# A change to a kernel

A Trainium2 kernel in raw Bass. Each change is traced through the code before it is run; then its result is given, and at the end why.

## The inputs

From the reference program:

~~~python
kernel_name = 'mk_xattn_ffn_d1_seqx_r8_259e78'
~~~

The reference program's inputs, by name, type and shape:

~~~text
x: float32 [4, 512, 128]
ctx_1024: float32 [4, 32, 128]
L0_xattn_Wq: float32 [128, 128]
L0_xattn_Wkv: float32 [128, 256]
L0_xattn_Wout: float32 [128, 128]
L0_xattn_bout: float32 [128]
L0_ffn_slot_query: float32 [1, 16, 128]
L0_ffn_d_Wq: float32 [128, 128]
L0_ffn_d_Wk: float32 [128, 128]
L0_ffn_d_Wv: float32 [128, 128]
L0_ffn_d_Wo: float32 [128, 128]
L0_ffn_d_bq: float32 [128]
L0_ffn_d_bk: float32 [128]
L0_ffn_d_bv: float32 [128]
L0_ffn_d_bo: float32 [128]
L0_ffn_c_Wq: float32 [128, 128]
L0_ffn_c_Wk: float32 [128, 128]
L0_ffn_c_Wv: float32 [128, 128]
L0_ffn_c_Wo: float32 [128, 128]
L0_ffn_c_bq: float32 [128]
L0_ffn_c_bk: float32 [128]
L0_ffn_c_bv: float32 [128]
L0_ffn_c_bo: float32 [128]
L0_ffn_e_ln_g: float32 [16, 128]
L0_ffn_e_ln_b: float32 [16, 128]
L0_ffn_e_W1: float32 [16, 128, 512]
L0_ffn_e_b1: float32 [16, 512]
L0_ffn_e_Wg: float32 [16, 128, 512]
L0_ffn_e_bg: float32 [16, 512]
L0_ffn_e_W2: float32 [16, 512, 128]
L0_ffn_e_b2: float32 [16, 128]
~~~

## The kernel

This version passes the check below. Parts that the changes do not touch are left out, as marked.

~~~python
from contextlib import ExitStack
import concourse.bass as bass
from concourse import mybir
F32 = mybir.dt.float32
BF16 = mybir.dt.bfloat16
ALU = mybir.AluOpType
ACT = mybir.ActivationFunctionType
AX = mybir.AxisListType
P = 128
B = 4
T = 512
NT = T // P
D = 128
H = 16
DH = D // H
MEM = 32
KEYS = MEM + T
S = 16
F = 512
FC = F // P
EPS = 1e-5
SCALE = DH ** -0.5
BIG = -1.0e30
HG = 4
NGB = H // HG
NGROUPS = B * NGB
LEAD = 2
TICKS = 14
UNITS = 11
Q_TERMS = [0, 0, 1, 1, 2, 0]
K_TERMS = [0, 1, 0, 1, 0, 2]
SHIFT_ROW = 2 * DH * len(Q_TERMS)
SLOTS = NGROUPS + 2
A_STATS, A_RSTD, A_NORM, A_T, A_Q, A_SPLITQ, A_K, A_SPLITK, A_V, A_VM = 0, 2, 4, 6, 8, 9, 10, 11, 25, 26
SLOT_QUERY_SLOT, SLOT_QUERY_TICK = 1, 6
SHIFT_TICK = 2
(P_TOK, P_ATT, P_OUT, P_STATS, P_RSTD, P_NORM, P_T, P_KD, P_VD, P_SD, P_QC, P_PT, P_PV, P_SUM) = (
    0, 4, 5, 6, 7, 8, 9, 10, 11, 12, 14, 15, 17, 19)
def projection_step(slot, tick):
    b = (slot + 1) // NGB + 1
    return (b, (slot + 1) % NGB * TICKS + tick) if slot >= -1 and b < B else (None, -1)
def finish_step(slot, tick):
    at = slot - NGB - 1
    return (at // NGB, at % NGB * TICKS + tick) if at >= 0 and at // NGB < B - 1 else (None, -1)
PROJ_USES = {A_T: "xnT", A_Q: "q", A_K: "k", A_V: "v", A_VM: "vmem"}
def count_uses():
    first = ["ctxT", "kmem"] + [(0, n) for n in PROJ_USES.values()]
    second = []
    for slot in range(-LEAD, SLOTS):
        for tick in range(TICKS):
            if tick == SHIFT_TICK and -LEAD <= slot - 1 and slot - 1 + LEAD < NGROUPS:
                first.append(("shift", slot - 1 + LEAD))
            if (slot, tick) == (SLOT_QUERY_SLOT, SLOT_QUERY_TICK):
                first += ["slotT", "slotq"]
            b, n = projection_step(slot, tick)
            if n in PROJ_USES:
                first.append((b, PROJ_USES[n]))
            b, n = finish_step(slot, tick)
            second += finish_uses(b, n)
    for n in range(P_SUM + 1):
        second += finish_uses(B - 1, n)
    return {n: i for i, n in enumerate(first)}, {n: i for i, n in enumerate(second)}
def finish_uses(b, n):
    if P_TOK <= n < P_TOK + NT:
        return [(b, "tok", n - P_TOK)]
    if n in (P_PT, P_PT + 1):
        return [(b, "pT", n - P_PT)]
    if n in (P_PV, P_PV + 1):
        return [(b, "pv", n - P_PV)]
    if n in (P_SD, P_SD + 1):
        return [(b, "sd", n - P_SD)]
    one = {P_ATT: "att", P_OUT: "out", P_T: "xn2T", P_QC: "qc", P_KD: "kd", P_VD: "vd", P_SUM: "sum"}
    return [(b, one[n])] if n in one else []
AREA0, AREA1 = count_uses()
CAUSAL_MADE = 6
CONSTS_MADE = CAUSAL_MADE + 7 + P // S
def program(nc, i, out):
    with ExitStack() as ctx:
        def sb(name, shape, dt=F32):
            return ctx.enter_context(nc.sbuf_tensor(name, shape, dt))
        def ps(name, shape, dt=F32):
            return ctx.enter_context(nc.psum_tensor(name, shape, dt))
        def sem(name):
            return ctx.enter_context(nc.semaphore(name))
# ... lines 85 to 129 left out
        qp = sb("qp", [P, 3, T], BF16)
        kp = sb("kp", [P, 3, KEYS], BF16)
        kmem = sb("kmem", [P, 3, B * MEM], BF16)
        res = sb("res", [P, T])
        resk = sb("resk", [P, T])
# ... lines 135 to 139 left out
        tailmax = [sb(f"tailmax{n}", [P, 2, 2]) for n in range(2)]
# ... lines 141 to 151 left out
        vd = sb("vd", [P, NT, D])
# ... lines 153 to 157 left out
        pd = sb("pd", [P, 2, T])
        pdT = sb("pdT", [P, 2, T])
# ... lines 160 to 221 left out
        NQ_DMA = [16 * (len(Q_TERMS) + (b >= 2)) for b in range(B)]
        ROWS_DMA = 16 * 6
        LATE_DMA = 16 * 12
        NK_DMA = 16 * (2 * len(K_TERMS))
        def wait_area(eng, sem_drained, n):
            if n:
                eng.wait_ge(sem_drained, n)
        def unit_of_scores(group, k):
            if k < 2:
                return 0, [2 * k, 2 * k + 1]
            return (k - 2) // 4 + 1, [(k - 2) % 4]
        def scores_cols(tile):
            return min(MEM + P * (tile + 1), 512)
        finish_banks = [area1, *score_bank, *scoreT_bank]
        bank_of, previous, last_in = {}, {}, {}
# ... lines 237 to 292 left out
            def shift_rows(group):
                sp.wait_ge(area0_drained, AREA0[("shift", group)] + 1)
                b, gl = divmod(group, NGB)
                sp.dma_start(q_stack[b % 2][SHIFT_ROW:SHIFT_ROW + 4, 2 * gl:2 * gl + 2, :],
                             shiftT[group % 2][:, :]).then_inc(shift_in[group % 2], 16)
# ... lines 298 to 358 left out
        def _(pool):
# ... lines 360 to 368 left out
            def rstd_of(n, done_stats, v, mvs, r, s_v, s_r):
                pool.wait_ge(done_stats, n + 1)
                nc.gpsimd.tensor_scalar(v, mvs, EPS, None, ALU.add).then_inc(s_v, 1)
                pool.wait_ge(s_v, n + 1)
                nc.gpsimd.tensor_tensor(r, v, mhalf[:, :], ALU.pow).then_inc(s_r, 1)
            def cut(n, parts, left, s_stacked):
                pool.wait_ge(res_done, n + 1)
                if s_stacked is not None:
                    pool.wait_ge(s_stacked[0], s_stacked[1])
                nc.gpsimd.tensor_copy(parts[1], left).then_inc(q_second, 1)
                pool.wait_ge(q_second, n + 1)
                nc.gpsimd.tensor_tensor(parts[2], left, parts[1], ALU.subtract).then_inc(q_third, 1)
            def cut_q(b):
                cut(2 * b, (None, qp[:, 1, :], qp[:, 2, :]), res[:, :],
                    (q_stacked[b - 1], NQ_DMA[b - 1]) if b else None)
            def cut_k(b):
                stacked = (k_stacked[b - 1], NK_DMA) if b else None
                cut(2 * b + 1, (None, kp[:, 1, MEM:], kp[:, 2, MEM:]), resk[:, :], stacked)
                pool.wait_ge(kmem_part, 3)
                nc.gpsimd.tensor_copy(kp[:, :, 0:MEM], kmem[:, :, MEM * b:MEM * (b + 1)]).then_inc(mem_copied, 1)
# ... lines 389 to 397 left out
            def add_row(n, b, row, normalised):
                pool.wait_ge(normalised, b + 1)
                xb = x[:, b, :, :]
                nc.gpsimd.tensor_tensor(xb, xb, row[:, :].unsqueeze(1).broadcast_to([P, NT, D]),
                                        ALU.add).then_inc(n, 1)
# ... lines 403 to 432 left out
            for slot in range(-LEAD, SLOTS):
                for tick in range(TICKS):
# ... lines 435 to 439 left out
                    if (slot, tick) == (NGB, 0):
                        pool.wait_ge(rows_in, ROWS_DMA)
                        nc.gpsimd.tensor_tensor(slot_rows[:, :], slot_rows[:, :], dbo_row[:, :],
                                                ALU.add).then_inc(o_pool, 1)
                    b, n = projection_step(slot, tick)
                    if n == A_RSTD:
                        rstd_of(b, stats_done, vare[:, :], mv[:, :, 1], rstd[:, :], vare_done, rstd_done)
                    if n == A_SPLITQ:
                        cut_q(b)
                    if n == A_SPLITK + 2:
                        add_row(x_b, b, bout_row, norm_done)
                    if n == A_SPLITK:
                        cut_k(b)
                    b, n = finish_step(slot, tick)
                    if n == P_RSTD:
                        rstd_of(b, stats2_done, vare2[:, :], mv2[:, :, 1], rstd2[:, :], vare2_done, rstd2_done)
# ... lines 456 to 480 left out
        def _(act):
# ... lines 482 to 492 left out
            def slot_queries():
                act.wait_ge(area0_filled, AREA0["slotT"] + 1)
                nc.scalar.activation(slotsT[:, :], area0[:, 0:S], ACT.Copy).then_inc(area0_drained, 1)
                act.wait_ge(area0_filled, AREA0["slotq"] + 1)
                nc.scalar.activation(qdT[:, :], area0[:, 0:S], ACT.Identity,
                                     bias=db["q"][:, 0:1]).then_inc(area0_drained, 1)
            def project(b, step):
                if step == A_T:
                    act.wait_ge(area0_filled, AREA0[(b, "xnT")] + 1)
                    nc.scalar.activation(xnT[:, :], area0[:, :], ACT.Copy).then_inc(area0_drained, 1)
                if step == A_Q:
                    act.wait_ge(area0_filled, AREA0[(b, "q")] + 1)
                    if b:
                        act.wait_ge(q_stacked[b - 1], NQ_DMA[b - 1])
                    nc.scalar.activation(qp[:, 0, :], area0[:, :], ACT.Copy).then_inc(q_first, 1)
                if step == A_K:
                    act.wait_ge(area0_filled, AREA0[(b, "k")] + 1)
                    if b:
                        act.wait_ge(k_stacked[b - 1], NK_DMA)
                    nc.scalar.activation(kp[:, 0, MEM:], area0[:, :], ACT.Copy).then_inc(k_first, 1)
                if step == A_V:
                    act.wait_ge(area0_filled, AREA0[(b, "v")] + 1)
                    if b < 2:
                        act.wait_ge(consts, (2, 4)[b])
                    if b >= 2:
                        act.wait_ge(pv_done, NGB * (b - 1))
                    nc.scalar.activation(v_aug[b % 2][:, :, :, 0:DH],
                                         area0[:, :].rearrange("p (t h d) -> p t h d", t=NT, d=DH),
                                         ACT.Copy).then_inc(area0_drained, 1)
            def finish(b, n):
                uses = finish_uses(b, n)
                if uses:
                    act_waits, bank = AREA1[uses[0]] + 1, bank_of[uses[0]]
                if n == P_ATT:
                    act.wait_ge(area1_filled, act_waits)
                    nc.scalar.activation(attT[:, :], bank[:, :], ACT.Copy).then_inc(attT_done, 1)
                if n == P_T:
                    act.wait_ge(area1_filled, act_waits)
                    nc.scalar.activation(xn2T[:, :], bank[:, :], ACT.Copy).then_inc(xn2T_done, 1)
                if n == P_QC:
                    act.wait_ge(area1_filled, act_waits)
                    nc.scalar.activation(qcT[:, b, :], bank[:, :], ACT.Identity,
                                         bias=cb["q"][:, 0:1]).then_inc(qc_done, 1)
                if n == P_KD:
                    act.wait_ge(area1_filled, act_waits)
                    nc.scalar.activation(kdT[:, :], bank[:, :], ACT.Identity,
                                         bias=db["k"][:, 0:1]).then_inc(kdT_done, 1)
                if n == P_VD:
                    act.wait_ge(area1_filled, act_waits)
                    nc.scalar.activation(vd[:, :, :].rearrange("p t d -> p (t d)"), bank[:, :],
                                         ACT.Copy).then_inc(vd_done, 1)
                if n in (P_SD, P_SD + 1):
                    c = n - P_SD
                    act.wait_ge(sd_chain, 2 * (2 * b + c + 1))
                    nc.scalar.activation(pd[:, c, :], bank[:, :], ACT.Exp, bias=sd_max[:, c:c + 1], scale=SCALE,
                                         accum_out=sd_sum[:, c:c + 1]).then_inc(sd_exp, 1)
                if n in (P_PT, P_PT + 1):
                    act.wait_ge(area1_filled, act_waits)
                    nc.scalar.activation(pdT[:, n - P_PT, :], bank[:, :], ACT.Copy).then_inc(pdT_done, 1)
            def exp_unit(group, u):
                m = UNITS * group + u
                act.wait_ge(scoreT_ready, m + 1)
                if u == 0 and group >= 2:
                    act.wait_ge(pv_done, group - 1)
                nc.scalar.activation(probs[group % 2][:, u, :], scoreT_bank[m % 2][:, :], ACT.Exp,
                                     scale=SCALE).then_inc(exp_done, 1)
            def copy_oT(group):
                act.wait_ge(pv_done, group + 1)
                b, gl = divmod(group, NGB)
                if b:
                    act.wait_ge(area1_filled, AREA1[(b - 1, "tok", NT - 1)] + 1)
                nc.scalar.activation(oT[:, gl, :], pv_bank[:, :], ACT.Copy).then_inc(oT_copied, 1)
            for step in range(A_VM + 1):
                project(0, step)
            for slot in range(-LEAD, SLOTS):
                for tick in range(TICKS):
                    if 0 <= slot < NGROUPS and tick < UNITS:
                        exp_unit(slot, tick)
                    if (slot, tick) == (SLOT_QUERY_SLOT, SLOT_QUERY_TICK):
                        slot_queries()
                    b, n = projection_step(slot, tick)
                    if b is not None:
                        project(b, n)
                    b, n = finish_step(slot, tick)
                    if b is not None:
                        finish(b, n)
                    if tick == 11 and 1 <= slot <= NGROUPS:
                        copy_oT(slot - 1)
            for n in range(P_SUM + 1):
                finish(B - 1, n)
            act.wait_ge(oh_ready, 2)
            act.wait_ge(hT_zeroed, 1)
            nc.scalar.activation(hT[:, :, 0:B], area1[:, 0:B * S].rearrange("p (b e) -> p e b", b=B),
                                 ACT.Copy).then_inc(hT_copied, 1)
            nc.scalar.activation(o_T[:, :], area1[:, B * S:2 * B * S], ACT.Copy).then_inc(hT_copied, 1)
            def copy_uvT(g):
# ... lines 589 to 609 left out
            def c_exponentiate(pair):
                act.wait_ge(c_shifted, pair + 1)
                nc.scalar.activation(c_exp[pair % 2], c_exp[pair % 2], ACT.Exp, scale=SCALE).then_inc(c_exped, 1)
# ... lines 613 to 623 left out
        def _(pe):
# ... lines 625 to 629 left out
            def use1(name):
                if previous[name] is not None:
                    pe.wait_ge(*read(previous[name]))
# ... lines 633 to 645 left out
            def project(b, step):
                if step in PROJ_USES:
                    use0((b, PROJ_USES[step]))
                if step == A_T:
                    pe.wait_ge(norm_done, b + 1)
                    for t in range(NT):
                        mm = nc.tensor.transpose(area0[:, P * t:P * (t + 1)], xn[:, t, :], ident[:, :])
                    mm.then_inc(area0_filled, 1)
                if step == A_Q:
                    nc.tensor.matmul(area0[:, :], wq_cols[:, :], xnT[:, :], start=True, stop=True).then_inc(area0_filled, 1)
                if step == A_K:
                    nc.tensor.matmul(area0[:, :], wk_cols[:, :], xnT[:, :], start=True, stop=True).then_inc(area0_filled, 1)
                if step == A_V:
                    for t in range(NT):
                        mm = nc.tensor.matmul(area0[:, P * t:P * (t + 1)], xnT[:, P * t:P * (t + 1)], wv,
                                              start=True, stop=True)
                    mm.then_inc(area0_filled, 1)
                if step == A_VM:
                    mem = ctxT[:, b, :, :].rearrange("p j m -> p (j m)")
                    nc.tensor.matmul(area0[:, 0:D], mem, wv, start=True, stop=True).then_inc(area0_filled, 1)
# ... lines 666 to 698 left out
            def shift_rows(group):
                use0(("shift", group))
                pe.wait_ge(max_chain, 3 * (group + 1))
                for t in range(NT):
                    mm = nc.tensor.transpose(shift_bank[0:8, P * t:P * (t + 1)],
                                             shift[group % 2][:, t].rearrange("p g a s -> p (g a s)"), identb[:, :])
                mm.then_inc(area0_filled, 1)
            def scoreT_unit(group, u):
                m = UNITS * group + u
                b, gl = divmod(group, NGB)
                if u == 0:
                    pe.wait_ge(shift_in[group % 2], 16 * (group // 2 + 1))
                if m >= 2:
                    pe.wait_ge(exp_done, m - 1)
                bank = scoreT_bank[m % 2]
                q, keys = q_stack[b % 2], k_stack[b % 2]
                def block_of(h, j, at):
                    return nc.tensor.matmul(bank[:, at:at + T - P * j], keys[:, h, MEM + P * j:MEM + P * (j + 1)],
                                            q[:, h // 2, P * j:T], start=(at == 0), stop=True, skip_group_check=True)
                if u < 4:
                    mm = block_of(HG * gl + u, 0, 0)
                elif u < 8:
                    block_of(HG * gl + u - 4, 1, 0)
                    mm = block_of(HG * gl + u - 4, 3, 384)
                elif u < 10:
                    for r in range(2):
                        mm = block_of(HG * gl + 2 * (u - 8) + r, 2, 256 * r)
                else:
                    for j in range(HG):
                        h = HG * gl + j
                        mm = nc.tensor.matmul(bank[32 * j:32 * j + MEM, :], keys[:, h, 0:MEM], q[:, h // 2, :],
                                              start=True, stop=True)
                mm.then_inc(scoreT_ready, 1)
            def pv_piece(group, piece):
                b, gl = divmod(group, NGB)
                pr, v = probs[group % 2], v_aug[b % 2]
                if piece == 0:
                    pe.wait_ge(exp_done, UNITS * (group + 1))
                    if gl == 0:
                        pe.wait_ge(area0_drained, AREA0[(b, "vmem")] + 1)
                    if group:
                        pe.wait_ge(oT_copied, group)
                    nc.tensor.matmul(pv_bank[:, :], v_mem[b % 2][:, gl, :], pr[:, 10, :], start=True, stop=False,
                                     skip_group_check=True)
                    return
                j = (0, 1, 2, 3)[piece - 1]
                pe.wait_ge(diag_done, 3 * group + (1, 2, 3, 3)[j])
                for hj in range(HG):
                    src = (pr[:, hj, :], pr[:, 4 + hj, 0:384], pr[:, 8 + hj // 2, 256 * (hj % 2):256 * (hj % 2) + 256],
                           pr[:, 4 + hj, 384:512])[j]
                    mm = nc.tensor.matmul(pv_bank[32 * hj:32 * hj + DH + 1, P * j:T], v[:, j, HG * gl + hj, :], src,
                                          start=False, stop=(j == 3), skip_group_check=True)
                if j == 3:
                    mm.then_inc(pv_done, 1)
            def finish(b, n):
                for name in finish_uses(b, n):
                    use1(name)
                    bank = bank_of[name]
                if P_TOK <= n < P_TOK + NT:
                    t = n - P_TOK
                    pe.wait_ge(oT_copied, NGB * (b + 1))
                    for gl in range(NGB):
                        mm = nc.tensor.transpose(bank[:, P * gl:P * (gl + 1)], oT[:, gl, P * t:P * (t + 1)], ident[:, :])
                elif n == P_ATT or n == P_T:
                    if n == P_T:
                        pe.wait_ge(norm2_done, b + 1)
                    else:
                        pe.wait_ge(*read((b, "tok", NT - 1)))
                        if b == 0:
                            pe.wait_ge(slot_w_in, 16 * 4)
                    for t in range(NT):
                        mm = nc.tensor.transpose(bank[:, P * t:P * (t + 1)], att[:, t, :], ident[:, :])
                elif n == P_OUT:
                    pe.wait_ge(attT_done, b + 1)
                    for t in range(NT):
                        mm = nc.tensor.matmul(bank[:, P * t:P * (t + 1)], attT[:, P * t:P * (t + 1)], wout[:, :],
                                              start=True, stop=True)
                elif n == P_QC:
                    pe.wait_ge(xn2T_done, b + 1)
                    mm = nc.tensor.matmul(bank[:, :], cw["q"][:, :], xn2T[:, :], start=True, stop=True)
                elif n == P_KD:
                    pe.wait_ge(xn2T_done, b + 1)
                    pe.wait_ge(late_w_in, LATE_DMA)
                    mm = nc.tensor.matmul(bank[:, :], dw["k"][:, :], xn2T[:, :], start=True, stop=True)
                elif n == P_VD:
                    for t in range(NT):
                        mm = nc.tensor.matmul(bank[:, P * t:P * (t + 1)], xn2T[:, P * t:P * (t + 1)], dw["v"][:, :],
                                              start=True, stop=True)
                elif n in (P_SD, P_SD + 1):
                    c = n - P_SD
                    pe.wait_ge(slotq_done, 1)
                    pe.wait_ge(kdT_done, b + 1)
                    mm = nc.tensor.matmul(bank[:, :], qd_heads[:, 8 * c:8 * c + 8, :].rearrange("p h s -> p (h s)"),
                                          kdT[:, :], start=True, stop=True)
                elif n in (P_PT, P_PT + 1):
                    pe.wait_ge(sd_exp, 2 * b + n - P_PT + 1)
                    for t in range(NT):
                        mm = nc.tensor.transpose(bank[:, P * t:P * (t + 1)], pd[:, n - P_PT, P * t:P * (t + 1)],
                                                 ident[:, :])
                elif n in (P_PV, P_PV + 1):
                    pe.wait_ge(pdT_done, 2 * b + n - P_PV + 1)
                    pe.wait_ge(vd_done, b + 1)
                    for t in range(NT):
                        mm = nc.tensor.matmul(bank[:, 0:D], pdT[:, n - P_PV, P * t:P * (t + 1)], vd[:, t, :],
                                              start=(t == 0), stop=(t == NT - 1))
                elif n == P_SUM:
                    pe.wait_ge(od_done, 2 * b + 2)
                    pe.wait_ge(pool_const, CONSTS_MADE)
                    for c in range(2):
                        mm = nc.tensor.matmul(bank[:, 0:S], od[:, c, :], slot_sel[:, :], start=(c == 0), stop=(c == 1))
                else:
                    return
                mm.then_inc(area1_filled, 1)
            for step in range(A_VM + 1):
                project(0, step)
            for slot in range(-LEAD, SLOTS):
                for tick in range(TICKS):
                    if slot + LEAD < NGROUPS:
                        score_unit(slot + LEAD, tick)
                    if 0 <= slot < NGROUPS and tick < UNITS:
                        scoreT_unit(slot, tick)
                    if 1 <= slot <= NGROUPS and tick % 2 == 0 and tick < 10:
                        pv_piece(slot - 1, tick // 2)
                    if tick == SHIFT_TICK and slot > -LEAD and slot - 1 + LEAD < NGROUPS:
                        shift_rows(slot - 1 + LEAD)
                    if (slot, tick) == (SLOT_QUERY_SLOT, SLOT_QUERY_TICK):
# ... lines 825 to 828 left out
                    b, n = finish_step(slot, tick)
                    if b is not None:
                        finish(b, n)
            for n in range(P_SUM + 1):
                finish(B - 1, n)
            pe.wait_ge(ad_done, B)
            nc.tensor.matmul(area0[0:B * S, 0:D], adT[:, :, :].rearrange("p b s -> p (b s)"), dw["o"][:, :],
# ... lines 836 to 938 left out
        def _(dve):
# ... lines 940 to 943 left out
            def norm_stats(n, src, st, m, done, per_tile):
                for t in range(NT):
                    nc.vector.bn_stats(st[:, t, :], src[:, t, :]).then_inc(per_tile, 1)
                dve.wait_ge(per_tile, NT * (n + 1))
                for t in range(NT):
                    ins = nc.vector.bn_aggr(m[:, t, :], st[:, t, :])
                ins.then_inc(done, 1)
            def normalise(n, src, dst, m, r, s_r, done):
                dve.wait_ge(s_r, n + 1)
                for t in range(NT):
                    ins = nc.vector.tensor_scalar(dst[:, t, :], src[:, t, :], m[:, t, 0:1], r[:, t:t + 1],
                                                  ALU.subtract, ALU.mult)
                ins.then_inc(done, 1)
# ... lines 957 to 960 left out
            def project(b, step):
                if step == A_STATS:
                    dve.wait_ge(x_in0 if b == 0 else x_in1, 16 if b == 0 else 16 * (B - 1))
                    norm_stats(b, x[:, b, :, :], stats, mv, stats_done, tile_stats)
                if step == A_NORM:
                    if b:
                        dve.wait_ge(area0_filled, AREA0[(b - 1, "xnT")] + 1)
                    normalise(b, x[:, b, :, :], xn, mv, rstd, rstd_done, norm_done)
                if step == A_Q:
                    dve.wait_ge(q_first, b + 1)
                    if b:
                        dve.wait_ge(q_third, 2 * b - 1)
                    nc.vector.tensor_tensor(res[:, :], area0[:, :], qp[:, 0, :], ALU.subtract).then_inc(res_done, 1)
                    dve.wait_ge(res_done, 2 * b + 1)
                    dve.sem_inc(area0_drained, 1)
                if step == A_K:
                    dve.wait_ge(k_first, b + 1)
                    if b:
                        dve.wait_ge(q_third, 2 * b)
                    nc.vector.tensor_tensor(resk[:, :], area0[:, :], kp[:, 0, MEM:], ALU.subtract).then_inc(res_done, 1)
                    dve.wait_ge(res_done, 2 * b + 2)
                    dve.sem_inc(area0_drained, 1)
                if step == A_VM:
                    dve.wait_ge(area0_filled, AREA0[(b, "vmem")] + 1)
                    dve.wait_ge(ones_set, HG * (1 + (b > 0)))
                    if b >= 2:
                        dve.wait_ge(pv_done, NGB * (b - 1))
                    for j in range(HG):
                        rows = slice(32 * j, 32 * j + 32)
                        ins = nc.vector.tensor_copy(
                            v_mem[b % 2][rows, :, 32 * j:32 * j + DH],
                            area0[rows, 0:D].rearrange("p (g j d) -> p g j d", g=NGB, j=HG)[:, :, j, :])
                    ins.then_inc(area0_drained, 1)
            def reduce_unit(group, k):
                n = TICKS * group + k
                tile, heads = unit_of_scores(group, k)
                dve.wait_ge(scores_ready, n + 1)
                bank = score_bank[n % 3]
                m, cols = rowmax[group % 2], scores_cols(tile)
                if tile == 0:
                    nc.vector.tensor_reduce(m[:, 0, :, k], bank[:, 0:2 * cols].rearrange("p (a n) -> p a n", a=2),
                                            AX.X, ALU.max)
                    nc.vector.tensor_reduce(tailmax[group % 2][:, :, k],
                                            bank[:, 2 * cols:2 * cols + 2 * MEM].rearrange("p (a n) -> p a n", a=2),
                                            AX.X, ALU.max).then_inc(scores_reduced, 1)
                else:
                    h = heads[0]
                    nc.vector.tensor_reduce(m[:, tile, h % 2, h // 2:h // 2 + 1], bank[:, 0:cols], AX.X,
                                            ALU.max).then_inc(scores_reduced, 1)
            def shift_of(group):
                m, sh = rowmax[group % 2], shift[group % 2]
                dve.wait_ge(scores_reduced, TICKS * (group + 1))
                if group >= 2:
                    dve.wait_ge(area0_filled, AREA0[("shift", group - 2)] + 1)
                last = m[:, NT - 1, :, :].rearrange("p g s -> p (g s)")
                nc.vector.tensor_tensor(last, last, tailmax[group % 2][:, :, :].rearrange("p g s -> p (g s)"),
                                        ALU.max).then_inc(max_chain, 1)
                dve.wait_ge(max_chain, 3 * group + 1)
                mm = m[:, :, :, :].rearrange("p t g s -> p (t g) s")
                hi = sh[:, :, :, 0, :].rearrange("p t g s -> p (t g) s")
                lo = sh[:, :, :, 1, :].rearrange("p t g s -> p (t g) s")
                nc.vector.tensor_scalar(hi, mm, -1.0, None, ALU.mult).then_inc(max_chain, 1)
                dve.wait_ge(max_chain, 3 * group + 2)
                nc.vector.scalar_tensor_tensor(out=lo, in0=mm, scalar=-1.0, in1=hi, op0=ALU.mult,
                                               op1=ALU.subtract).then_inc(max_chain, 1)
                dve.wait_ge(area0_filled, AREA0[("shift", group)] + 1)
                if group >= 2:
                    dve.wait_ge(shift_in[group % 2], 16 * (group // 2))
                nc.vector.tensor_copy(shiftT[group % 2][:, :], area0[:, :].bitcast(BF16)[0:8, 0:T])\
                    .then_inc(area0_drained, 1)
            def finish(b, n):
                for name in finish_uses(b, n):
                    filled, bank = AREA1[name] + 1, bank_of[name]
                if P_TOK <= n < P_TOK + NT:
                    t = n - P_TOK
                    if t == 0 and b:
                        dve.wait_ge(att_done, NT * b)
                    heads = bank[:, :].rearrange("p (h c) -> p h c", h=H)
                    dve.wait_ge(area1_filled, filled)
                    nc.vector.reciprocal(rden[:, t, :], heads[:, :, DH]).then_inc(rden_done, 1)
                    dve.wait_ge(rden_done, NT * b + t + 1)
                    nc.vector.tensor_tensor(att[:, t, :].rearrange("p (h d) -> p h d", h=H), heads[:, :, 0:DH],
                                            rden[:, t, :].unsqueeze(2).broadcast_to([P, H, DH]),
                                            ALU.mult).then_inc(att_done, 1)
                if n == P_OUT:
                    dve.wait_ge(area1_filled, filled)
                    dve.wait_ge(x_b, b + 1)
                    xb = x[:, b, :, :].rearrange("p t d -> p (t d)")
                    nc.vector.tensor_tensor(xb, bank[:, :], xb, ALU.add).then_inc(x_added, 1)
                if n == P_STATS:
                    dve.wait_ge(x_added, b + 1)
                    norm_stats(b, x[:, b, :, :], stats2, mv2, stats2_done, tile_stats2)
                if n == P_NORM:
                    normalise(b, x[:, b, :, :], xn2, mv2, rstd2, rstd2_done, norm2_done)
                if n in (P_SD, P_SD + 1):
                    c = n - P_SD
                    dve.wait_ge(area1_filled, filled)
                    nc.vector.tensor_reduce(sd_max[:, c:c + 1], bank[:, :], AX.X, ALU.max,
                                            negate=True).then_inc(sd_chain, 1)
                    dve.wait_ge(sd_chain, 2 * (2 * b + c) + 1)
                    nc.vector.tensor_scalar(sd_max[:, c:c + 1], sd_max[:, c:c + 1], SCALE, None,
                                            ALU.mult).then_inc(sd_chain, 1)
                if n in (P_PV, P_PV + 1):
                    c = n - P_PV
                    dve.wait_ge(area1_filled, filled)
                    dve.wait_ge(sd_exp, 2 * b + c + 1)
                    nc.vector.reciprocal(sd_r[:, c:c + 1], sd_sum[:, c:c + 1]).then_inc(sd_recip, 1)
                    dve.wait_ge(sd_recip, 2 * b + c + 1)
                    nc.vector.scalar_tensor_tensor(
                        out=od[:, c, :].rearrange("p (h d) -> p h d", h=H),
                        in0=bank[:, 0:D].rearrange("p (h d) -> p h d", h=H), scalar=sd_r[:, c:c + 1],
                        in1=slot_head[:, c, :].unsqueeze(2).broadcast_to([P, H, DH]),
                        op0=ALU.mult, op1=ALU.mult).then_inc(od_done, 1)
                if n == P_SUM:
                    dve.wait_ge(area1_filled, filled)
                    nc.vector.tensor_scalar(adT[:, b, :], bank[:, 0:S], db["v"][:, 0:1], None,
                                            ALU.add).then_inc(ad_done, 1)
# ... lines 1078 to 1082 left out
            dve.wait_ge(kmem_part, 1)
            nc.vector.tensor_tensor(resk[:, 0:P], area0[:, 0:P], kmem[:, 0, :], ALU.subtract).then_inc(kmem_part, 1)
            dve.wait_ge(kmem_part, 2)
            nc.vector.tensor_copy(kmem[:, 1, :], resk[:, 0:P]).then_inc(area0_drained, 1)
            dve.wait_ge(area0_drained, AREA0["kmem"] + 1)
            nc.vector.tensor_tensor(kmem[:, 2, :], resk[:, 0:P], kmem[:, 1, :], ALU.subtract).then_inc(kmem_part, 1)
            for step in range(A_STATS + 1, A_VM + 1):
                project(0, step)
            for slot in range(-LEAD, SLOTS):
                for tick in range(TICKS):
                    if slot + LEAD < NGROUPS:
                        reduce_unit(slot + LEAD, tick)
                    if tick == SHIFT_TICK and slot > -LEAD and slot - 1 + LEAD < NGROUPS:
                        shift_of(slot - 1 + LEAD)
                    if (slot, tick) == (-1, 12):
                        nc.vector.memset(q1[SHIFT_ROW:P, :].bitcast(U32), 0).then_inc(q_zeroed, 1)
                        nc.vector.memset(v_mem[1][:, :, :], 0.0).then_inc(v_zero, 1)
                        nc.vector.memset(zero_rows[:, :], 0.0).then_inc(consts, 1)
                        dve.wait_ge(v_zero, 2)
                        values_ones(1)
                    b, n = projection_step(slot, tick)
                    if b is not None:
                        project(b, n)
                    b, n = finish_step(slot, tick)
                    if b is not None:
                        finish(b, n)
            for n in range(P_SUM + 1):
                finish(B - 1, n)
            dve.wait_ge(scoreT_ready, UNITS * NGROUPS)
            nc.vector.memset(hT, 0.0).then_inc(hT_zeroed, 1)
            dve.wait_ge(oh_ready, 1)
# ... lines 1114 to 1197 left out
INS = ["x", "ctx_1024", "L0_xattn_Wq", "L0_xattn_Wkv", "L0_xattn_Wout", "L0_xattn_bout", "L0_ffn_slot_query",
# ... lines 1199 to 1202 left out
def kernel(**inputs):
# ... lines 1204 to 1208 left out
    for name in INS:
        a = np.ascontiguousarray(inputs[name])
        arrays[f"in_{name}"] = a
        args[name] = nc.dram_tensor(f"in_{name}", a.shape, mybir.dt.from_np(a.dtype), kind="ExternalInput").ap()
    out = nc.dram_tensor("out", (B, T, D), F32, kind="ExternalOutput").ap()
# ... lines 1214 to 1217 left out
~~~

## The check

Each version is built for the chip and then run in the instruction-level simulator with its race detector on. The run must end, and the outputs must be finite and agree with the reference within bounds. A version can fail by a data race, a semaphore race, a deadlock, NaN or inf, wrong values, a read of memory that it has not written, or a refusal by the build. The simulator fills memory that was never written with NaN and refuses most reads of bytes that still belong to an earlier tile.

## Change 1, to the kernel above

~~~diff
--- before.py
+++ after.py
@@ -31,15 +31,23 @@
 K_TERMS = [0, 1, 0, 1, 0, 2]
 SHIFT_ROW = 2 * DH * len(Q_TERMS)
 SLOTS = NGROUPS + 2
-A_STATS, A_RSTD, A_NORM, A_T, A_Q, A_SPLITQ, A_K, A_SPLITK, A_V, A_VM = 0, 2, 4, 6, 8, 9, 10, 11, 25, 26
-SLOT_QUERY_SLOT, SLOT_QUERY_TICK = 1, 6
-SHIFT_TICK = 2
-(P_TOK, P_ATT, P_OUT, P_STATS, P_RSTD, P_NORM, P_T, P_KD, P_VD, P_SD, P_QC, P_PT, P_PV, P_SUM) = (
-    0, 4, 5, 6, 7, 8, 9, 10, 11, 12, 14, 15, 17, 19)
+A_STATS, A_RSTD, A_NORM, A_T, A_Q, A_K, A_V, A_VM = 0, 2, 4, 7, 9, 13, 28, 30
+A_END = A_VM + 3
+SLOT_QUERY_SLOT, SLOT_QUERY_TICK = 1, 7
+MAX_TICK, SHIFT_TICK = 1, 4
+PV_TICKS = (2, 5, 8, 11, 12)
+P_TOK, P_ATT, P_OUT, P_STATS, P_RSTD, P_NORM, P_T = (2, 4, 6, 8), 11, 14, 15, 17, 19, 22
+P_KD, P_VD, P_SD, P_QC, P_PT, P_PV, P_SUM = 25, 28, (31, 34), 37, (40, 42), (45, 47), 50
+P_END = P_SUM + 2
+READ = 1
+SCORE_UNITS = [(3, (0,)), (0, (0, 1)), (2, (0,)), (1, (0,)), (3, (1,)), (1, (1,)), (2, (1,)),
+               (3, (2,)), (1, (2,)), (0, (2, 3)), (2, (2,)), (3, (3,)), (1, (3,)), (2, (3,))]
 def projection_step(slot, tick):
+    slot, tick = slot + tick // TICKS, tick % TICKS
     b = (slot + 1) // NGB + 1
     return (b, (slot + 1) % NGB * TICKS + tick) if slot >= -1 and b < B else (None, -1)
 def finish_step(slot, tick):
+    slot, tick = slot + tick // TICKS, tick % TICKS
     at = slot - NGB - 1
     return (at // NGB, at % NGB * TICKS + tick) if at >= 0 and at // NGB < B - 1 else (None, -1)
 PROJ_USES = {A_T: "xnT", A_Q: "q", A_K: "k", A_V: "v", A_VM: "vmem"}
@@ -57,18 +65,13 @@
                 first.append((b, PROJ_USES[n]))
             b, n = finish_step(slot, tick)
             second += finish_uses(b, n)
-    for n in range(P_SUM + 1):
+    for n in range(P_END):
         second += finish_uses(B - 1, n)
     return {n: i for i, n in enumerate(first)}, {n: i for i, n in enumerate(second)}
 def finish_uses(b, n):
-    if P_TOK <= n < P_TOK + NT:
-        return [(b, "tok", n - P_TOK)]
-    if n in (P_PT, P_PT + 1):
-        return [(b, "pT", n - P_PT)]
-    if n in (P_PV, P_PV + 1):
-        return [(b, "pv", n - P_PV)]
-    if n in (P_SD, P_SD + 1):
-        return [(b, "sd", n - P_SD)]
+    for at, what in ((P_TOK, "tok"), (P_PT, "pT"), (P_PV, "pv"), (P_SD, "sd")):
+        if n in at:
+            return [(b, what, at.index(n))]
     one = {P_ATT: "att", P_OUT: "out", P_T: "xn2T", P_QC: "qc", P_KD: "kd", P_VD: "vd", P_SUM: "sum"}
     return [(b, one[n])] if n in one else []
 AREA0, AREA1 = count_uses()
@@ -227,9 +230,7 @@
             if n:
                 eng.wait_ge(sem_drained, n)
         def unit_of_scores(group, k):
-            if k < 2:
-                return 0, [2 * k, 2 * k + 1]
-            return (k - 2) // 4 + 1, [(k - 2) % 4]
+            return SCORE_UNITS[k]
         def scores_cols(tile):
             return min(MEM + P * (tile + 1), 512)
         finish_banks = [area1, *score_bank, *scoreT_bank]
@@ -372,10 +373,8 @@
                 pool.wait_ge(s_v, n + 1)
                 nc.gpsimd.tensor_tensor(r, v, mhalf[:, :], ALU.pow).then_inc(s_r, 1)
             def cut(n, parts, left, s_stacked):
-                pool.wait_ge(res_done, n + 1)
                 if s_stacked is not None:
                     pool.wait_ge(s_stacked[0], s_stacked[1])
-                nc.gpsimd.tensor_copy(parts[1], left).then_inc(q_second, 1)
                 pool.wait_ge(q_second, n + 1)
                 nc.gpsimd.tensor_tensor(parts[2], left, parts[1], ALU.subtract).then_inc(q_third, 1)
             def cut_q(b):
@@ -444,12 +443,12 @@
                     b, n = projection_step(slot, tick)
                     if n == A_RSTD:
                         rstd_of(b, stats_done, vare[:, :], mv[:, :, 1], rstd[:, :], vare_done, rstd_done)
-                    if n == A_SPLITQ:
+                    if n == A_Q + 4:
                         cut_q(b)
-                    if n == A_SPLITK + 2:
+                    if n == A_K + 4:
+                        cut_k(b)
+                    if n == A_K + 6:
                         add_row(x_b, b, bout_row, norm_done)
-                    if n == A_SPLITK:
-                        cut_k(b)
                     b, n = finish_step(slot, tick)
                     if n == P_RSTD:
                         rstd_of(b, stats2_done, vare2[:, :], mv2[:, :, 1], rstd2[:, :], vare2_done, rstd2_done)
@@ -497,20 +496,26 @@
                 nc.scalar.activation(qdT[:, :], area0[:, 0:S], ACT.Identity,
                                      bias=db["q"][:, 0:1]).then_inc(area0_drained, 1)
             def project(b, step):
-                if step == A_T:
+                if step == A_T + READ:
                     act.wait_ge(area0_filled, AREA0[(b, "xnT")] + 1)
                     nc.scalar.activation(xnT[:, :], area0[:, :], ACT.Copy).then_inc(area0_drained, 1)
-                if step == A_Q:
+                if step == A_Q + READ:
                     act.wait_ge(area0_filled, AREA0[(b, "q")] + 1)
                     if b:
                         act.wait_ge(q_stacked[b - 1], NQ_DMA[b - 1])
                     nc.scalar.activation(qp[:, 0, :], area0[:, :], ACT.Copy).then_inc(q_first, 1)
-                if step == A_K:
+                if step == A_Q + 3:
+                    act.wait_ge(res_done, 2 * b + 1)
+                    nc.scalar.activation(qp[:, 1, :], res[:, :], ACT.Copy).then_inc(q_second, 1)
+                if step == A_K + READ:
                     act.wait_ge(area0_filled, AREA0[(b, "k")] + 1)
                     if b:
                         act.wait_ge(k_stacked[b - 1], NK_DMA)
                     nc.scalar.activation(kp[:, 0, MEM:], area0[:, :], ACT.Copy).then_inc(k_first, 1)
-                if step == A_V:
+                if step == A_K + 3:
+                    act.wait_ge(res_done, 2 * b + 2)
+                    nc.scalar.activation(kp[:, 1, MEM:], resk[:, :], ACT.Copy).then_inc(q_second, 1)
+                if step == A_V + READ:
                     act.wait_ge(area0_filled, AREA0[(b, "v")] + 1)
                     if b < 2:
                         act.wait_ge(consts, (2, 4)[b])
@@ -541,14 +546,15 @@
                     act.wait_ge(area1_filled, act_waits)
                     nc.scalar.activation(vd[:, :, :].rearrange("p t d -> p (t d)"), bank[:, :],
                                          ACT.Copy).then_inc(vd_done, 1)
-                if n in (P_SD, P_SD + 1):
-                    c = n - P_SD
+                if n - 1 in P_SD:
+                    c = P_SD.index(n - 1)
+                    bank = bank_of[(b, "sd", c)]
                     act.wait_ge(sd_chain, 2 * (2 * b + c + 1))
                     nc.scalar.activation(pd[:, c, :], bank[:, :], ACT.Exp, bias=sd_max[:, c:c + 1], scale=SCALE,
                                          accum_out=sd_sum[:, c:c + 1]).then_inc(sd_exp, 1)
-                if n in (P_PT, P_PT + 1):
+                if n in P_PT:
                     act.wait_ge(area1_filled, act_waits)
-                    nc.scalar.activation(pdT[:, n - P_PT, :], bank[:, :], ACT.Copy).then_inc(pdT_done, 1)
+                    nc.scalar.activation(pdT[:, P_PT.index(n), :], bank[:, :], ACT.Copy).then_inc(pdT_done, 1)
             def exp_unit(group, u):
                 m = UNITS * group + u
                 act.wait_ge(scoreT_ready, m + 1)
@@ -562,10 +568,12 @@
                 if b:
                     act.wait_ge(area1_filled, AREA1[(b - 1, "tok", NT - 1)] + 1)
                 nc.scalar.activation(oT[:, gl, :], pv_bank[:, :], ACT.Copy).then_inc(oT_copied, 1)
-            for step in range(A_VM + 1):
+            for step in range(A_END):
                 project(0, step)
             for slot in range(-LEAD, SLOTS):
                 for tick in range(TICKS):
+                    if tick == 0 and 2 <= slot:
+                        copy_oT(slot - 2)
                     if 0 <= slot < NGROUPS and tick < UNITS:
                         exp_unit(slot, tick)
                     if (slot, tick) == (SLOT_QUERY_SLOT, SLOT_QUERY_TICK):
@@ -573,12 +581,10 @@
                     b, n = projection_step(slot, tick)
                     if b is not None:
                         project(b, n)
-                    b, n = finish_step(slot, tick)
+                    b, n = finish_step(slot, tick - READ)
                     if b is not None:
                         finish(b, n)
-                    if tick == 11 and 1 <= slot <= NGROUPS:
-                        copy_oT(slot - 1)
-            for n in range(P_SUM + 1):
+            for n in range(P_END):
                 finish(B - 1, n)
             act.wait_ge(oh_ready, 2)
             act.wait_ge(hT_zeroed, 1)
@@ -754,8 +760,8 @@
                 for name in finish_uses(b, n):
                     use1(name)
                     bank = bank_of[name]
-                if P_TOK <= n < P_TOK + NT:
-                    t = n - P_TOK
+                if n in P_TOK:
+                    t = P_TOK.index(n)
                     pe.wait_ge(oT_copied, NGB * (b + 1))
                     for gl in range(NGB):
                         mm = nc.tensor.transpose(bank[:, P * gl:P * (gl + 1)], oT[:, gl, P * t:P * (t + 1)], ident[:, :])
@@ -784,22 +790,24 @@
                     for t in range(NT):
                         mm = nc.tensor.matmul(bank[:, P * t:P * (t + 1)], xn2T[:, P * t:P * (t + 1)], dw["v"][:, :],
                                               start=True, stop=True)
-                elif n in (P_SD, P_SD + 1):
-                    c = n - P_SD
+                elif n in P_SD:
+                    c = P_SD.index(n)
                     pe.wait_ge(slotq_done, 1)
                     pe.wait_ge(kdT_done, b + 1)
                     mm = nc.tensor.matmul(bank[:, :], qd_heads[:, 8 * c:8 * c + 8, :].rearrange("p h s -> p (h s)"),
                                           kdT[:, :], start=True, stop=True)
-                elif n in (P_PT, P_PT + 1):
-                    pe.wait_ge(sd_exp, 2 * b + n - P_PT + 1)
+                elif n in P_PT:
+                    c = P_PT.index(n)
+                    pe.wait_ge(sd_exp, 2 * b + c + 1)
                     for t in range(NT):
-                        mm = nc.tensor.transpose(bank[:, P * t:P * (t + 1)], pd[:, n - P_PT, P * t:P * (t + 1)],
+                        mm = nc.tensor.transpose(bank[:, P * t:P * (t + 1)], pd[:, c, P * t:P * (t + 1)],
                                                  ident[:, :])
-                elif n in (P_PV, P_PV + 1):
-                    pe.wait_ge(pdT_done, 2 * b + n - P_PV + 1)
+                elif n in P_PV:
+                    c = P_PV.index(n)
+                    pe.wait_ge(pdT_done, 2 * b + c + 1)
                     pe.wait_ge(vd_done, b + 1)
                     for t in range(NT):
-                        mm = nc.tensor.matmul(bank[:, 0:D], pdT[:, n - P_PV, P * t:P * (t + 1)], vd[:, t, :],
+                        mm = nc.tensor.matmul(bank[:, 0:D], pdT[:, c, P * t:P * (t + 1)], vd[:, t, :],
                                               start=(t == 0), stop=(t == NT - 1))
                 elif n == P_SUM:
                     pe.wait_ge(od_done, 2 * b + 2)
@@ -809,7 +817,7 @@
                 else:
                     return
                 mm.then_inc(area1_filled, 1)
-            for step in range(A_VM + 1):
+            for step in range(A_END):
                 project(0, step)
             for slot in range(-LEAD, SLOTS):
                 for tick in range(TICKS):
@@ -817,8 +825,8 @@
                         score_unit(slot + LEAD, tick)
                     if 0 <= slot < NGROUPS and tick < UNITS:
                         scoreT_unit(slot, tick)
-                    if 1 <= slot <= NGROUPS and tick % 2 == 0 and tick < 10:
-                        pv_piece(slot - 1, tick // 2)
+                    if 1 <= slot <= NGROUPS and tick in PV_TICKS:
+                        pv_piece(slot - 1, PV_TICKS.index(tick))
                     if tick == SHIFT_TICK and slot > -LEAD and slot - 1 + LEAD < NGROUPS:
                         shift_rows(slot - 1 + LEAD)
                     if (slot, tick) == (SLOT_QUERY_SLOT, SLOT_QUERY_TICK):
@@ -829,7 +837,7 @@
                     b, n = finish_step(slot, tick)
                     if b is not None:
                         finish(b, n)
-            for n in range(P_SUM + 1):
+            for n in range(P_END):
                 finish(B - 1, n)
             pe.wait_ge(ad_done, B)
             nc.tensor.matmul(area0[0:B * S, 0:D], adT[:, :, :].rearrange("p b s -> p (b s)"), dw["o"][:, :],
@@ -966,21 +974,21 @@
                     if b:
                         dve.wait_ge(area0_filled, AREA0[(b - 1, "xnT")] + 1)
                     normalise(b, x[:, b, :, :], xn, mv, rstd, rstd_done, norm_done)
-                if step == A_Q:
+                if step == A_Q + 2:
                     dve.wait_ge(q_first, b + 1)
                     if b:
                         dve.wait_ge(q_third, 2 * b - 1)
                     nc.vector.tensor_tensor(res[:, :], area0[:, :], qp[:, 0, :], ALU.subtract).then_inc(res_done, 1)
                     dve.wait_ge(res_done, 2 * b + 1)
                     dve.sem_inc(area0_drained, 1)
-                if step == A_K:
+                if step == A_K + 2:
                     dve.wait_ge(k_first, b + 1)
                     if b:
                         dve.wait_ge(q_third, 2 * b)
                     nc.vector.tensor_tensor(resk[:, :], area0[:, :], kp[:, 0, MEM:], ALU.subtract).then_inc(res_done, 1)
                     dve.wait_ge(res_done, 2 * b + 2)
                     dve.sem_inc(area0_drained, 1)
-                if step == A_VM:
+                if step == A_VM + READ:
                     dve.wait_ge(area0_filled, AREA0[(b, "vmem")] + 1)
                     dve.wait_ge(ones_set, HG * (1 + (b > 0)))
                     if b >= 2:
@@ -998,9 +1006,9 @@
                 bank = score_bank[n % 3]
                 m, cols = rowmax[group % 2], scores_cols(tile)
                 if tile == 0:
-                    nc.vector.tensor_reduce(m[:, 0, :, k], bank[:, 0:2 * cols].rearrange("p (a n) -> p a n", a=2),
+                    nc.vector.tensor_reduce(m[:, 0, :, heads[0] // 2], bank[:, 0:2 * cols].rearrange("p (a n) -> p a n", a=2),
                                             AX.X, ALU.max)
-                    nc.vector.tensor_reduce(tailmax[group % 2][:, :, k],
+                    nc.vector.tensor_reduce(tailmax[group % 2][:, :, heads[0] // 2],
                                             bank[:, 2 * cols:2 * cols + 2 * MEM].rearrange("p (a n) -> p a n", a=2),
                                             AX.X, ALU.max).then_inc(scores_reduced, 1)
                 else:
@@ -1023,6 +1031,7 @@
                 dve.wait_ge(max_chain, 3 * group + 2)
                 nc.vector.scalar_tensor_tensor(out=lo, in0=mm, scalar=-1.0, in1=hi, op0=ALU.mult,
                                                op1=ALU.subtract).then_inc(max_chain, 1)
+            def shift_copy(group):
                 dve.wait_ge(area0_filled, AREA0[("shift", group)] + 1)
                 if group >= 2:
                     dve.wait_ge(shift_in[group % 2], 16 * (group // 2))
@@ -1031,8 +1040,8 @@
             def finish(b, n):
                 for name in finish_uses(b, n):
                     filled, bank = AREA1[name] + 1, bank_of[name]
-                if P_TOK <= n < P_TOK + NT:
-                    t = n - P_TOK
+                if n in P_TOK:
+                    t = P_TOK.index(n)
                     if t == 0 and b:
                         dve.wait_ge(att_done, NT * b)
                     heads = bank[:, :].rearrange("p (h c) -> p h c", h=H)
@@ -1052,16 +1061,16 @@
                     norm_stats(b, x[:, b, :, :], stats2, mv2, stats2_done, tile_stats2)
                 if n == P_NORM:
                     normalise(b, x[:, b, :, :], xn2, mv2, rstd2, rstd2_done, norm2_done)
-                if n in (P_SD, P_SD + 1):
-                    c = n - P_SD
+                if n in P_SD:
+                    c = P_SD.index(n)
                     dve.wait_ge(area1_filled, filled)
                     nc.vector.tensor_reduce(sd_max[:, c:c + 1], bank[:, :], AX.X, ALU.max,
                                             negate=True).then_inc(sd_chain, 1)
                     dve.wait_ge(sd_chain, 2 * (2 * b + c) + 1)
                     nc.vector.tensor_scalar(sd_max[:, c:c + 1], sd_max[:, c:c + 1], SCALE, None,
                                             ALU.mult).then_inc(sd_chain, 1)
-                if n in (P_PV, P_PV + 1):
-                    c = n - P_PV
+                if n in P_PV:
+                    c = P_PV.index(n)
                     dve.wait_ge(area1_filled, filled)
                     dve.wait_ge(sd_exp, 2 * b + c + 1)
                     nc.vector.reciprocal(sd_r[:, c:c + 1], sd_sum[:, c:c + 1]).then_inc(sd_recip, 1)
@@ -1086,14 +1095,16 @@
             nc.vector.tensor_copy(kmem[:, 1, :], resk[:, 0:P]).then_inc(area0_drained, 1)
             dve.wait_ge(area0_drained, AREA0["kmem"] + 1)
             nc.vector.tensor_tensor(kmem[:, 2, :], resk[:, 0:P], kmem[:, 1, :], ALU.subtract).then_inc(kmem_part, 1)
-            for step in range(A_STATS + 1, A_VM + 1):
+            for step in range(A_STATS + 1, A_END):
                 project(0, step)
             for slot in range(-LEAD, SLOTS):
                 for tick in range(TICKS):
                     if slot + LEAD < NGROUPS:
                         reduce_unit(slot + LEAD, tick)
-                    if tick == SHIFT_TICK and slot > -LEAD and slot - 1 + LEAD < NGROUPS:
+                    if tick == MAX_TICK and slot > -LEAD and slot - 1 + LEAD < NGROUPS:
                         shift_of(slot - 1 + LEAD)
+                    if tick == SHIFT_TICK + READ and slot > -LEAD and slot - 1 + LEAD < NGROUPS:
+                        shift_copy(slot - 1 + LEAD)
                     if (slot, tick) == (-1, 12):
                         nc.vector.memset(q1[SHIFT_ROW:P, :].bitcast(U32), 0).then_inc(q_zeroed, 1)
                         nc.vector.memset(v_mem[1][:, :, :], 0.0).then_inc(v_zero, 1)
@@ -1103,10 +1114,10 @@
                     b, n = projection_step(slot, tick)
                     if b is not None:
                         project(b, n)
-                    b, n = finish_step(slot, tick)
+                    b, n = finish_step(slot, tick - READ)
                     if b is not None:
                         finish(b, n)
-            for n in range(P_SUM + 1):
+            for n in range(P_END):
                 finish(B - 1, n)
             dve.wait_ge(scoreT_ready, UNITS * NGROUPS)
             nc.vector.memset(hT, 0.0).then_inc(hT_zeroed, 1)
~~~

### Trace

1. The diff, hunk by hunk.
   - Constants: new projection and finish ticks, tuples for `P_TOK`, `P_SD`, `P_PT`, `P_PV`, a `SCORE_UNITS` order, `READ = 1`. `A_SPLITQ` and `A_SPLITK` go.
   - `projection_step` and `finish_step` normalise the tick. `finish_uses` looks up tuples.
   - `unit_of_scores` reads the table.
   - Pool: `cut` loses the `res_done` wait and the `parts[1]` copy; its calls move to `A_Q + 4` and `A_K + 4`, and `add_row` to `A_K + 6`.
   - ACT: reads one step later; new copies into `qp[:, 1, :]` and `kp[:, 1, MEM:]` increment `q_second`; `copy_oT(slot - 2)` moves to tick 0; `finish` lags by `READ`; the exp of sd sits one step after the fill.
   - PE: tuple lookups, `PV_TICKS`, later shift tick.
   - DVE: subtractions at +2, vmem copy at +1, max columns by `heads[0] // 2`, `shift_of` at tick 1, `shift_copy` at tick 5, lagged finish.

2. Does the table cover each score once? Tile 3 appears with heads 0,1,2,3, tile 1 with 0,1,2,3, tile 2 with 0,1,2,3, tile 0 with (0,1) and (2,3): 14 units, equal to `TICKS`. The tile-0 column was `k` (0, 1); it is now `heads[0] // 2`, 0 for (0,1) and 1 for (2,3). That matches the layout `m[:, tile, h % 2, h // 2]`. `tailmax` uses the same index, and the max is taken only after `scores_reduced` reaches `TICKS * (group + 1)`. The tile-0 `m` reduce carries no increment, but a later reduce on VectorE's strict FIFO queue does. The body of `score_unit` is left out; it is given tile and heads through the same function.

3. Area0 order. For b = 1 the projection starts at slot -1: xnT tick 7, q tick 9, k tick 13, v n = 28 at slot 1 tick 0, vmem n = 30 at slot 1 tick 2. Shifts fall at tick 4 of slots -1, 0, 1. `count_uses` appends shift, slot query at (1, 7), projection; PE issues in that same order. So the fill numbers agree with PE. At slot 0, shift group 1 at tick 4 is n = 18, after DVE's drain of k at n = 15 (tick 1). At slot 1, DVE drains vmem at tick 3, before the shift at tick 4. The shift is drained by `shift_copy` at tick 5, before xnT at tick 7 in slot -1. No use has to wait for something later on its own timeline.

4. The q split. Is `res` read before it is written? ACT at `A_Q + 3` waits `res_done, 2 * b + 1`, raised by DVE's subtraction at `A_Q + 2`, which waits `q_first` from ACT at `A_Q + 1`. Pool's `cut` then waits `q_second, n + 1` with n = 2b. ACT raises `q_second` in order q(0), k(0), q(1), k(1), so values 1, 2, 3, 4 match n + 1. ACT has already waited `res_done`, so the read of `left` on Pool is ordered through it.

5. Is `qp[:, 1, :]` overwritten too early? For b = 1, ACT at `A_Q + READ` waits `q_stacked[0]` at `NQ_DMA[0]`, and the new copy follows it on the same queue. Full stacking includes the part-2 rows, which exist only after Pool's subtraction, the other reader of part 1; the DMA wait lines themselves are left out. `kp` has the same wait on `k_stacked`. `res` is rewritten only after `q_third, 2 * b - 1` and `resk` after `2 * b`; those subtractions follow the ACT reads. Only ACT now increments `q_second` in the printed lines. SBUF fp32 to SBUF bf16 is a legal ScalarE copy and rounds as Pool's copy did.

6. Could ACT's new wait deadlock around slot 0? For b = 1 the k copy is n = 16, slot 0 tick 2, after `exp_unit(0, 0)`. That unit needs `shift_in` for group 0, whose bytes DVE copies at slot -1 tick 5 and SP ships. A cycle would need SP to stand on the stacking of k(1) before `shift_rows(0)`. Queue order in the SP block is left out; the printed tick order puts the shift first. This stays the chief unseen risk.

7. PV chain. Group g: pieces at slot g + 1, ticks 2, 5, 8, 11, 12. `pv_done` reaches g + 1 at tick 12. ACT's `copy_oT(g)` is at slot g + 2 tick 0, before `exp_unit(g + 2, 0)`, which waits `pv_done, g + 1`. PE's piece 0 of g + 1 at slot g + 2 tick 2 waits `oT_copied, g + 1`. Slots 2 to 17 give copies 0 to 15, all sixteen. For g = 4, `copy_oT` at slot 6 waits tok 3 of batch 0, filled at slot 5 tick 8. That fill needs `oT_copied` 4, and copy 3 is at slot 5 tick 0. No cycle arises. Piece j = 2 waits diag count 3, one already met for j = 3.

8. Finish order. PE fills at n; ACT and DVE run n at the next tick, with `finish_step(slot, -1)` mapping to the previous slot's tick 13.
   - tok 2, 4, 6, 8 are read at 3, 5, 7, 9; att 11 follows; ACT copies at 12; out 14, DVE 15, stats DVE tick 16, Pool rstd tick 17, normalise tick 20, T 22.
   - kd 25, vd 28. sd 31: DVE max tick 32, ACT exp tick 33, next fill 34. The second: DVE 35, ACT 36, qc 37.
   - pT 40, 42; pv 45, 47; sum 50, read at 51, below the 56 steps of four slots.
   The exp takes `bank_of[(b, "sd", c)]` explicitly, since `uses` is empty at 32 and 35. `sd_chain` equals `2 * (2 * b + c + 1)` after the second DVE operation.

9. The last batch runs `range(P_END)` = 52, reaching 36 for the last exp and 50 for the sum. Before the loop, `A_END` = 33 covers vmem's read at 31. Batch 0's Pool steps are left out; they would go through the same functions.

10. Values. V for b = 2 is read at n = 29, slot 5 tick 1, waiting `pv_done` 4, which comes at slot 4 tick 12; vmem at slot 5 tick 3 waits the same. For b = 1, `consts` 4 and the ones come from DVE at slot -1 tick 12, before slot 1. `add_row` at n = 19 still waits `norm_done`, and P_OUT waits `x_b`.

11. Moved shift. `shift_of` at tick 1 works on `rowmax[group % 2]` while units of group + 1 fill the other buffer. PE's transposes wait `max_chain, 3 * (group + 1)`; `shift_copy` waits `area0_filled` and the old `shift_in`. Splitting the function drops neither wait.

12. Weighing. The printed waits give consistent counts and an acyclic order. The riskiest new access is Pool's read of `res` and `qp[:, 1, :]` after the `res_done` wait left; `pool.wait_ge(q_second, n + 1)`, raised by ACT after its own `res_done` wait, closes it. Leftover doubt rests on the unseen SP order and on unseen uses of removed names. The forecast is a pass.

Verdict before the run: it passes the check (chance of passing: 77 in 100).

### Result

The version passed the check.

## Why change 1 passed

A near version deadlocked:

~~~text
DeadlockException: Deadlock detected!
simulate(): machine quiescent with 56 timeline(s) still parked — deadlock:
  core 0 I-183: parked on SemWait { wait: SyncWait { sync_type: semaphore, id: 120, ant_name: Some("area0_drained"), wait_mode: sem_ge_imm, wait_value: Some(26), wait_reg: None }, receive_overhead_ns: 0 }
  core 0 I-1958: parked on SemWait { wait: SyncWait { sync_type: semaphore, id: 120, ant_name: Some("area0_drained"), wait_mode: sem_ge_imm, wait_value: Some(24), wait_reg: None }, receive_overhead_ns: 29 }
[cut]
~~~

From that version to this one:

~~~diff
--- before.py
+++ after.py
@@ -32,5 +32,5 @@
 SHIFT_ROW = 2 * DH * len(Q_TERMS)
 SLOTS = NGROUPS + 2
-A_STATS, A_RSTD, A_NORM, A_T, A_Q, A_K, A_V, A_VM = 0, 2, 4, 7, 9, 13, 22, 24
+A_STATS, A_RSTD, A_NORM, A_T, A_Q, A_K, A_V, A_VM = 0, 2, 4, 7, 9, 13, 28, 30
 A_END = A_VM + 3
 SLOT_QUERY_SLOT, SLOT_QUERY_TICK = 1, 7
~~~

The place most easily broken is the value projection for b = 2. ACT's read of it into `v_aug[b % 2]` waits `pv_done, NGB * (b - 1)`, which is 4. PE raises that count with group 3's last piece, at slot 4 tick 12 under `PV_TICKS = (2, 5, 8, 11, 12)`.

With `A_V, A_VM = 28, 30`, PE fills v at slot 5 tick 0 and vmem at tick 2. Both come after tick 12 of slot 4 in PE's own program, so ACT's wait can be met.

The near version had 22 and 24: v at slot 4 tick 8, vmem at tick 10. Before filling vmem, PE must see v drained. ACT cannot drain it until `pv_done` is 4, and PE issues that piece only at tick 12, behind its own wait.

The message fits on a recount of area0 for that version: v of b = 2 is use 23, vmem 24, shift 6 is 25. The wait for 24 is likely PE's `use0` for vmem, whose body is left out. The wait for 26 is likely SP's `AREA0[("shift", group)] + 1` for group 6.

The rule comes from the code: an engine must not wait on a drain that needs its own later instruction. The run settles the simulator only; on a chip, not run.

The trace in hindsight. Step 10 decided it: "`pv_done` 4, which comes at slot 4 tick 12" against a read at slot 5 tick 1. It gives the right order without saying that PE would otherwise block itself at vmem; step 3 walked only b = 1, where that wait does not exist.

Step 9 is false in "reaching 36 for the last exp": that loop calls `finish(B - 1, n)` without the lag, so the last exp is at n = 35, from `n - 1 in P_SD` with 34.

Steps 5 and 6 rested on left-out stacking and SP lines. The pass settles step 6's doubt about a cycle through SP and the unseen uses of removed names, in the simulator.

To carry over. When a schedule moves the fill of a shared PSUM area, place it against every count its reader waits on: if the filling engine raises that count later in its own order and must first see the area drained, it deadlocks. Walk the batch where the conditional wait first applies, here b = 2.
